# A change to a kernel

A Trainium2 kernel in raw Bass. Each change is traced through the code before it is run; then its result is given, and at the end why.

## The inputs

The reference program's inputs, by name, type and shape:

~~~text
x: float32 [128, 128, 128]
adj: float32 [128, 128, 128]
nodemask: float32 [128, 128]
L0_gnn_W1: float32 [5, 128, 256]
L0_gnn_b1: float32 [5, 256]
L0_gnn_W2: float32 [5, 256, 128]
L0_gnn_b2: float32 [5, 128]
L0_gnn_fusion_w: float32 [5]
L0_ffn_Wg: float32 [8, 128]
L0_ffn_bg: float32 [8]
L0_ffn_W1: float32 [8, 512, 128]
L0_ffn_b1: float32 [8, 512]
L0_ffn_W2: float32 [8, 128, 512]
L0_ffn_b2: float32 [8, 128]
L1_gnn_W: float32 [128, 128]
L1_gnn_b: float32 [128]
L1_ffn_sW1: float32 [128, 128]
L1_ffn_sb1: float32 [128]
L1_ffn_sW2: float32 [128, 128]
L1_ffn_sb2: float32 [128]
L1_ffn_sW3: float32 [128, 128]
L1_ffn_sb3: float32 [128]
L1_ffn_eW1: float32 [4, 128, 128]
L1_ffn_eb1: float32 [4, 128]
L1_ffn_eW2: float32 [4, 128, 64]
L1_ffn_eb2: float32 [4, 64]
L1_ffn_eW3: float32 [4, 64, 128]
L1_ffn_eb3: float32 [4, 128]
L1_ffn_gW: float32 [128, 4]
L1_ffn_gb: float32 [4]
~~~

## The kernel

This version passes the check below. Parts that the changes do not touch are left out, as marked.

~~~python
import numpy as np
import concourse.bass as bass
from concourse import mybir
from contextlib import ExitStack
F32 = mybir.dt.float32
F16 = mybir.dt.float16
F32R = mybir.dt.float32r
I32 = mybir.dt.int32
U16 = mybir.dt.uint16
ALU = mybir.AluOpType
ACT = mybir.ActivationFunctionType
AX = mybir.AxisListType
P = 128
B = 128
N = P
D = P
R = 4
# ... lines 18 to 37 left out
E1 = 4
KV = 97
# ... lines 40 to 42 left out
def consts():
# ... lines 44 to 49 left out
    before = (i[:, None] < i[None, :]).astype(np.float32)
# ... lines 51 to 55 left out
        np.broadcast_to(np.arange(P, dtype=np.float32), (P, P)),
# ... lines 57 to 62 left out
        np.broadcast_to(np.arange(P, dtype=np.float32), (P, P)),
        np.broadcast_to(np.arange(NCOL, dtype=np.float32), (P, NCOL)),
    ], axis=1).astype(np.float16)
    selp = np.zeros((2 * R * E1, R, 2, P), np.float32)
    for k in range(R):
        for e in range(E1):
            selp[k * E1 + e::R * E1, k, e // 2, (e % 2) * 64:(e % 2) * 64 + 64] = 1
    return cf, ch, sel, selp
# ... lines 71 to 75 left out
def build(nc, x_tok, x_grp, a_grp, w_grp, fus, wg, bg, w_exp, a_t, w_gcn, b_gcn, mask_t,
# ... lines 77 to 82 left out
    with top:
        def alloc(ctx, name, shape, dt=F32):
            return ctx.enter_context(nc.sbuf_tensor(name, shape, dt))
        def bank(ctx, name, shape, dt=F32):
            return ctx.enter_context(nc.psum_tensor(name, shape, dt))
        def sem(name):
            return top.enter_context(nc.semaphore(name))
# ... lines 90 to 135 left out
        with ExitStack() as ctx:
# ... lines 137 to 198 left out
            with nc.Block() as block:
# ... lines 200 to 233 left out
                def _(pool):
# ... lines 235 to 237 left out
                    plus = ident.unsqueeze(1).to_broadcast([P, R, P])
# ... lines 239 to 325 left out
                def _(dve):
                    nc.vector.memset(ones[:, :], 1.0).then_inc(set_, 1)
                    dve.wait_ge(c_loaded, 48)
                    nc.vector.reduce_max(fm[:, 0:1], fw[:, :], AX.X).then_inc(fus_s, 1)
# ... lines 330 to 332 left out
                    nc.vector.reduce_sum(fm[:, 1:2], fe[:, :], AX.X).then_inc(fus_s, 1)
# ... lines 334 to 336 left out
                    nc.vector.tensor_scalar(fw[:, :], fe[:, :], fm[:, 2:3], None, ALU.mult).then_inc(fus_s, 1)
                    dve.wait_ge(fus_s, 5)
                    for g in range(len(GROUPS)):
                        a = sum(GB[:g])
                        last = nc.vector.tensor_copy(wb[:, a:a + GB[g]], fw[:, g:g + 1].to_broadcast([P, GB[g]]))
# ... lines 342 to 344 left out
                    def body(i, p, first, middle, back):
# ... lines 346 to 352 left out
                        if middle:
                            dve.wait_ge(y_done, j)
                            nc.vector.tensor_tensor(ys[:, :, :], p_y[:, :, :],
                                                    dinv[q][:, :].unsqueeze(2).to_broadcast([P, R, D]), ALU.mult)\
# ... lines 357 to 365 left out
                        if back:
                            dve.wait_ge(z_done, j - 1)
                            nc.vector.tensor_tensor(zs[:, :, :], p_z[:, :, :],
                                                    dinv[p][:, :].unsqueeze(2).to_broadcast([P, R, D]), ALU.mult)\
                              .then_inc(zs_ready, 1)
                        if first:
# ... lines 372 to 377 left out
                            nc.vector.tensor_scalar(nz[p][:, :], nz[p][:, :], -1.0, 1.0, ALU.mult, ALU.add)\
                              .then_inc(dinv_s, 1)
                        if middle:
# ... lines 381 to 383 left out
                            nc.vector.tensor_scalar(wdi[q][:, :], dinv[q][:, :], wb[:, bass.ds(j - 1, 1)], None,
                                                    ALU.mult)
                            nc.vector.tensor_scalar(b2w[q][:, :], wj[q][:, GWID - D:GWID], wb[:, bass.ds(j - 1, 1)],
                                                    None, ALU.mult).then_inc(b2_s, 1)
                        if first:
                            dve.wait_ge(dinv_s, 3 * j + 1)
                            dve.wait_ge(root_done, j + 1)
                            nc.vector.tensor_tensor(dinv[p][:, :], nz[p][:, :], root[p][:, R:2 * R], ALU.mult)\
                              .then_inc(dinv_s, 1)
                            dve.wait_ge(dinv_s, 3 * j + 2)
                            nc.vector.tensor_tensor(dsc[p][:, :], dinv[p][:, :], root[p][:, 0:R], ALU.mult)\
                              .then_inc(dinv_s, 1)
                            dve.wait_ge(dinv_s, 3 * j + 3)
                            for k in range(R):
                                last = nc.vector.tensor_scalar(xs[p][:, k, :], xg[p][:, k, :], mv[p][:, k, 0:1],
                                                               dsc[p][:, k:k + 1], ALU.subtract, ALU.mult)
                            last.then_inc(xs_ready, 1)
                        if back:
                            dve.wait_ge(o_done, j - 1)
                            dve.wait_ge(b2_s, j - 1)
                            for k in range(R):
                                last = nc.vector.scalar_tensor_tensor(os_[p][:, k, :], p_o[:, k, :],
                                                                      wdi[p][:, k:k + 1], b2w[p][:, :],
                                                                      ALU.mult, ALU.add)
# ... lines 408 to 414 left out
        with ExitStack() as ctx:
# ... lines 416 to 449 left out
            with nc.Block() as block:
# ... lines 451 to 545 left out
                def _(dve):
# ... lines 547 to 550 left out
                    def body(i, p, first, second, third, last_):
# ... lines 552 to 554 left out
                        if third:
                            dve.wait_ge(root_done, j - 1)
                            nc.vector.scalar_tensor_tensor(nb[p][:, :], mv[p][:, :, 0], -1.0, root[p][:, :],
                                                           ALU.mult, ALU.mult).then_inc(nb_ready, 1)
# ... lines 559 to 575 left out
                        if first:
                            dve.wait_ge(an_loaded[p], 8 * i + 16)
                            dve.sem_inc(passed, 1)
                            nc.vector.tensor_reduce(part[:, bass.ds(j, 1), :].rearrange("p a n -> p (a n)"),
                                                    an[p][:, :, :].rearrange("p m n -> p n m"), AX.X, ALU.add)\
                              .then_inc(deg_ready, 1)
                        if last_:
                            dve.wait_ge(lg_done, j - 2)
                            nc.vector.tensor_tensor(lg[:, bass.ds(RG * (j - 3), RG), :],
                                                    p_lg[:, 0:RG * E0].rearrange("p (b e) -> p b e", e=E0),
                                                    bgs[:, :].unsqueeze(1).to_broadcast([P, RG, E0]), ALU.add)\
                              .then_inc(lg_ready, 1)
                    turns4(dve, NB, body)
        with ExitStack() as ctx:
# ... lines 590 to 636 left out
            with nc.Block() as block:
                @block.gpsimd
                def _(pool):
                    pool.wait_ge(deg_safe, 1)
                    nc.gpsimd.tensor_tensor(dis_g[:, :], deg[:, :], mhalf[:, 0:1].to_broadcast([P, N]), ALU.pow)\
# ... lines 642 to 678 left out
                def _(dve):
# ... lines 680 to 684 left out
                    pri = cf[:, CF_PRI:CF_PRI + E0].unsqueeze(1).to_broadcast([P, B, E0])
                    flat = lambda t: t[:, :, :].rearrange("p b e -> p (b e)")
                    step(nc.vector.tensor_reduce(deg[:, :], part[:, :, :].rearrange("p j n -> p n j"), AX.X, ALU.add))
                    nc.vector.tensor_scalar(deg[:, :], deg[:, :], 1.0, 1e-8, ALU.add, ALU.add).then_inc(deg_safe, 1)
                    src = lg
                    for k in range(2):
                        step(nc.vector.tensor_reduce(top_s[k][:, :], src[:, :, :], AX.X, ALU.max))
                        step(nc.vector.tensor_tensor(wide[:, :, :], src[:, :, :],
                                                     top_s[k][:, :].unsqueeze(2).to_broadcast([P, B, E0]),
                                                     ALU.is_equal))
                        step(nc.vector.tensor_tensor(wide[:, :, :], wide[:, :, :], pri, ALU.mult))
                        step(nc.vector.tensor_reduce(pm[:, :], wide[:, :, :], AX.X, ALU.max))
                        step(nc.vector.tensor_tensor(mask[k][:, :, :], wide[:, :, :],
                                                     pm[:, :].unsqueeze(2).to_broadcast([P, B, E0]), ALU.is_equal))
                        if k == 0:
                            step(nc.vector.scalar_tensor_tensor(flat(lg), flat(mask[0]), BIG, flat(lg),
                                                                ALU.mult, ALU.add))
# ... lines 702 to 705 left out
                    step(nc.vector.tensor_copy(iota_l[:, :, :],
                                               ch[:, CH_I:CH_I + P].unsqueeze(2).to_broadcast([P, P, TB])))
                    dve.wait_ge(tot_done, 1)
                    nc.vector.tensor_copy(tot[:, :], p_tot[:, 0:E0]).then_inc(tot_ready, 1)
                    nc.vector.tensor_tensor(tu[:, :, :], p_tot[:, 0:E0].unsqueeze(2).to_broadcast([P, E0, B]),
                                            ch[:, CH_U:CH_U + P].unsqueeze(1).to_broadcast([P, E0, B]), ALU.mult)\
# ... lines 712 to 717 left out
                    step(nc.vector.tensor_tensor(b8[:, :, :], ntl[:, :].unsqueeze(1).to_broadcast([P, E0, E0]),
                                                 cf[:, CF_B8:CF_B8 + E0 * E0].rearrange("p (a b) -> p a b", b=E0),
                                                 ALU.mult))
                    step(nc.vector.tensor_reduce(base[:, :], b8[:, :, :], AX.X, ALU.add))
                    nc.vector.tensor_tensor(end[:, :], base[:, :], ntl[:, :], ALU.add)
                    step(nc.vector.tensor_scalar(base_r[:, :], base[:, :], float(TILE), None, ALU.mult))
                    step(nc.vector.tensor_tensor(tge[:, :, :],
                                                 cf[:, CF_J:CF_J + NTP].unsqueeze(2).to_broadcast([P, NTP, E0]),
                                                 end[:, :].unsqueeze(1).to_broadcast([P, NTP, E0]), ALU.is_ge))
                    step(nc.vector.tensor_reduce(tex[:, :], tge[:, :, :], AX.X, ALU.add))
                    step(nc.vector.tensor_scalar(texp[:, :], tex[:, :], float(E0 - 1), None, ALU.min))
                    for hb in range(2):
                        dve.wait_ge(rank_done, hb + 1)
                        e = slice(hb * E0 // 2, (hb + 1) * E0 // 2)
                        step(nc.vector.tensor_tensor(posf[:, e, :], p_rank[:, e, :],
                                                     base_r[:, e].unsqueeze(2).to_broadcast([P, E0 // 2, B]), ALU.add))
                    for k in range(2):
                        step(nc.vector.tensor_tensor(wide[:, :, :], mask[k][:, :, :],
                                                     posf[:, :, :].rearrange("p e b -> p b e"), ALU.mult))
                        step(nc.vector.tensor_reduce(pos_f[:, k, :], wide[:, :, :], AX.X, ALU.add))
# ... lines 738 to 746 left out
                    step(nc.vector.tensor_tensor(prob[:, 1, :], dif[:, :], prob[:, 0, :], ALU.mult))
                    iota_c = ch[:, CH_H:CH_H + NCOL]
                    for m in range(B // TB):
                        if m >= 2:
                            dve.wait_ge(hot_used, m - 1)
                        for k in range(2):
                            nc.vector.tensor_tensor(lc[m % 2][:, k, :, :], iota_l[:, :, :],
                                                    lo_h[:, k, TB * m:TB * m + TB].unsqueeze(1)
                                                    .to_broadcast([P, P, TB]), ALU.is_equal)
                        for t in range(TB):
                            b = TB * m + t
                            for k in range(2):
                                last = nc.vector.tensor_scalar(hh[m % 2][:, t, k, :], iota_c, hi_f[:, k, b:b + 1],
                                                               cf[:, CF_C + b:CF_C + b + 1], ALU.is_equal, ALU.mult)
# ... lines 761 to 773 left out
        w1 = alloc(top, "w1", [P, E1, P])
        w2 = alloc(top, "w2", [P, E1, P // 2])
        w3 = alloc(top, "w3", [P, 2, D])
        be = alloc(top, "be", [P, E1 + 2])
        vraw = alloc(top, "vraw", [KV, R, D])
        gws = alloc(top, "gws", [P, E1])
        gbs = alloc(top, "gbs", [P, E1])
        selraw = alloc(top, "selraw", [2 * R * E1, R, 2, P])
        c_loaded = sem("l_consts_loaded")
        NC = 13
        with ExitStack() as ctx:
# ... lines 785 to 819 left out
            with nc.Block() as block:
                @block.sync
                def _(sp):
                    for dst, src in ((wgcn[:, :], w_gcn), (bgcn[:, :], b_gcn), (maskt[:, :], mask_t),
                                     (ws[:, :], w_s), (bs[:, :], b_s), (w1[:, :, :], e_w1), (w2[:, :, :], e_w2),
                                     (w3[:, :, :], e_w3), (be[:, :], b_e), (vraw[:, :, :], b_out),
                                     (gws[:, :], gw), (gbs[:, :], gb), (selraw[:, :, :, :], selp_d)):
# ... lines 827 to 966 left out
                    def take_1(j, p, w):
                        nc.vector.tensor_copy(bc[p][:, :], w[:, WW:EW])
                        take(j, p, w, 0, w1_ready)
                    def x_lo(j, p):
                        dve.wait_ge(xh_ready, j + 1)
                        nc.vector.tensor_tensor(xl[p][:, :], p_x[:, :, :].rearrange("p r d -> p (r d)"),
                                                xh[p][:, :].bitcast(F32), ALU.subtract).then_inc(xl_ready, 1)
                    def h_lo(j, c):
                        dve.wait_ge(hh_ready, HC * j + c + 1)
                        nc.vector.tensor_tensor(hl[:, c, :], hr[c % 2][:, :], hh[:, c, :].bitcast(F32), ALU.subtract)\
                          .then_inc(hl_ready, 1)
                    def rows(j, p):
                        dve.wait_ge(y_done, j + 1)
                        nc.vector.tensor_scalar(yt[p][:, :], p_y[p][:, :], bc[p][:, HC:HC + 1], None,
                                                ALU.add).then_inc(yt_ready, 1)
                    def turn(i, p, after, before):
                        j = i + p
                        q = 1 - p
                        if after and before:
                            w = of_tile(j + 1)
                        h_lo(j, 0)
                        if before:
                            rows(j - 1, q)
                        if after and before:
                            dve.wait_ge(yt_ready, j)
                            take_1(j + 1, q, w)
                        h_lo(j, 1)
                        if after:
                            x_lo(j + 1, q)
                        h_lo(j, 2)
                        if after and before:
                            take(j + 1, q, w, 1, w2_ready)
                        h_lo(j, 3)
                    for t in range(2):
                        w = of_tile(t)
                        take_1(t, t, w)
                        take(t, t, w, 1, w2_ready)
                    x_lo(0, 0)
                    turn(0, 0, True, False)
                    turn(0, 1, True, True)
                    with dve.Fori(2, NTP - 3, 2) as i:
                        turn(i, 0, True, True)
                        turn(i, 1, True, True)
                    turn(NTP - 2, 0, True, True)
                    turn(NTP - 2, 1, False, True)
                    rows(NTP - 1, 1)
# ... lines 1013 to 1019 stand in the diff
            yg = [alloc(ctx, f"yg{p}", [P, 2, R, D]) for p in range(2)]
            idx = [alloc(ctx, f"idx{p}", [P, 2, R], I32) for p in range(2)]
            st = [alloc(ctx, f"st_l{k}", [P, R, 6]) for k in range(2)]
            mv = [alloc(ctx, f"mv_l{k}", [P, R, 2]) for k in range(2)]
            pre = [alloc(ctx, f"pre_l{k}", [P, R]) for k in range(2)]
            root = [alloc(ctx, f"root_l{k}", [P, R]) for k in range(2)]
            rd = alloc(ctx, "rd", [P, R])
            nbm = alloc(ctx, "nbm", [P, R])
            nb = [alloc(ctx, f"nb{k}", [P, R]) for k in range(2)]
            xn = [alloc(ctx, f"xn{k}", [P, R, D]) for k in range(2)]
            agt = alloc(ctx, "agt", [P, W])
            x4t = alloc(ctx, "x4t", [P, W])
            x4h = alloc(ctx, "x4h", [P, W], F32R)
            x4l = alloc(ctx, "x4l", [P, W], F32R)
            w1h = alloc(ctx, "w1h", [P, E1 + 1, P], F32R)
            w1l = alloc(ctx, "w1l", [P, E1 + 1, P], F32R)
            gr = alloc(ctx, "gr", [P, R, D])
            hs = [alloc(ctx, f"hs{k}", [P, W]) for k in range(2)]
            he = [alloc(ctx, f"he{e}", [P, W]) for e in range(E1)]
            rp = [alloc(ctx, f"rp{k}", [P, W]) for k in range(2)]
            rc = [alloc(ctx, f"rc{k}", [P, W]) for k in range(2)]
            cw = alloc(ctx, "cw", [P, R, E1])
            cws = alloc(ctx, "cws", [P, P // (R * E1), R, E1], F32R)
            cwt = alloc(ctx, "cwt", [KV, P], F32R)
            outx = [alloc(ctx, f"outx{p}", [P, R, D]) for p in range(2)]
            sm = [alloc(ctx, f"sm{k}", [P, R, E1]) for k in range(6)]
            sv = [alloc(ctx, f"sv{k}", [P, R]) for k in range(8)]
            p_h = [bank(ctx, f"p_lh{k}", [P, W]) for k in range(2)]
            p_ta = bank(ctx, "p_ta", [P, R, D])
            p_tb = bank(ctx, "p_tb", [P, R, D])
            p_lg = bank(ctx, "p_llg", [P, 512])
            p_cb = [bank(ctx, f"p_cb{k}", [P, R, D]) for k in range(2)]
            p_out = bank(ctx, "p_out", [P, R, D])
            flat = lambda t: t[:, :, :].rearrange("p r d -> p (r d)")
            set_ = sem("l_set")
            v_s = sem("l_v_s")
            sum_done = sem("l_sum_done")
            cw_s = sem("l_cw_s")
            a_loaded = pair("l_a_loaded")
            gathered = pair("l_gathered")
            idx_ready = sem("l_idx_ready")
            a_ready = sem("l_a_ready")
            x2_ready = sem("l_x2_ready")
            pre_ready = [sem(f"l_pre_ready{k}") for k in range(2)]
            root_done = [sem(f"l_root_done{k}") for k in range(2)]
            nb_ready = [sem(f"l_nb_ready{k}") for k in range(2)]
            ln = [sem(f"l_norm_steps{k}") for k in range(2)]
            x3_ready = sem("l_x3_ready")
            rd_s = sem("l_rd_steps")
            weigh = sem("l_weigh_steps")
            sx = sem("l_router_steps")
            xn_ready = [sem(f"l_xn_ready{k}") for k in range(2)]
            ag_done = sem("l_ag_done")
            agt_ready = sem("l_agt_ready")
            t4_done = sem("l_t4_done")
            x4t_ready = sem("l_x4t_ready")
            x4h_ready = sem("l_x4h_ready")
            x4l_ready = sem("l_x4l_ready")
            w1_s = sem("l_w1_s")
            hl_done = sem("l_hl_done")
            gr_ready = sem("l_gr_ready")
            lg_done = sem("l_lg_done")
            d_ready = sem("l_d_ready")
            exp_done = sem("l_exp_done")
# ... lines 1084 to 1089 stand in the diff
            rc_ready = sem("l_rc_ready")
            out_done = sem("l_out_done")
            out_ready = sem("l_out_ready")
            stored = pair("l_stored")
            SX = 17
            with nc.Block() as block:
                @block.sync
                def _(sp):
                    def load(j, p):
                        sp.dma_start(at[p][:, :, :], a_t[:, bass.ds(R * j, R), :]).then_inc(a_loaded[p], 16)
                    def body(i, p, complete, norm, aggregate, hidden, finish):
                        j = i + p
                        if complete and aggregate:
                            sp.wait_ge(ag_done, j - 1)
                        if complete:
                            load(j, p)
                        if finish:
                            sp.wait_ge(out_ready, j - 2)
                            sp.dma_start(out.rearrange("b n d -> n b d")[:, bass.ds(R * (j - 4), R), :],
                                         outx[p][:, :, :]).then_inc(stored[p], 16)
                    turns5(sp, NB, body)
                    for p in range(2):
                        sp.wait_ge(stored[p], 8 * NB + 1)
                @block.gpsimd
                def _(pool):
                    def rows(j, p, c, ks):
                        for k in ks:
                            pool.indirect_dma_start(
                                out=yg[p][:, c, k, :], out_offset=None, in_=y_d,
                                in_offset=bass.IndirectOffsetOnAxis(ap=idx[p][:, c, k:k + 1], axis=0))\
                                .then_inc(gathered[p], 16)
                    def roots(n, k):
                        pool.wait_ge(pre_ready[k], n)
                        nc.gpsimd.tensor_tensor(root[k][:, :], pre[k][:, :], mhalf[:, 0:R], ALU.pow)\
                          .then_inc(root_done[k], 1)
                    def body(i, p, complete, norm, aggregate, hidden, finish):
                        j = i + p
                        q = 1 - p
                        more = complete and not (isinstance(j, int) and j == NB - 1)
                        if more:
                            pool.wait_ge(idx_ready, j + 2)
                            if norm:
                                pool.wait_ge(x2_ready, 2 * j)
                            pool.sem_inc(passed, 1)
                            rows(j + 1, q, 0, range(R))
                        if complete:
# ... lines 1136 to 1139 left out
                            roots(j - 1, 1)
                        if more:
                            rows(j + 1, q, 1, range(R // 2, R))
                    pool.wait_ge(idx_ready, 1)
                    rows(0, 0, 0, range(R))
                    rows(0, 0, 1, range(R))
                    turns5(pool, NB, body)
                @block.scalar
                def _(act):
                    act.sem_inc(stored[0], 1)
                    act.sem_inc(stored[1], 1)
                    act.wait_ge(set_, 2)
                    def relu(c, u, dst, bias):
                        act.wait_ge(h_done, 8 * c + u + 1)
                        nc.scalar.activation(dst, p_h[u % 2][:, :], ACT.Relu, bias=bias).then_inc(h_ready, 1)
                    def normalise(b, k, scale):
                        act.wait_ge(nb_ready[k], b + 1)
                        act.sem_inc(passed, 1)
                        for r in range(R):
                            last = nc.scalar.activation(
                                xn[k][:, r, :], xtok[:, bass.ds(R * b + r, 1), :].rearrange("p a d -> p (a d)"),
                                ACT.Identity, scale=scale[:, r:r + 1], bias=nb[k][:, r:r + 1])
                        last.then_inc(xn_ready[k], 1)
                    def body(i, p, complete, norm, aggregate, hidden, finish):
                        j = i + p
                        c = j - 3
                        if finish:
                            act.wait_ge(rc_ready, 2 * j - 7)
                            relu(j - 4, 5, rp[0][:, :], be[:, E1:E1 + 1])
                        if hidden:
                            act.wait_ge(t4_done, j - 2)
                            nc.scalar.activation(x4t[:, :], flat(p_tb), ACT.Copy).then_inc(x4t_ready, 1)
                            act.wait_ge(x4t_ready, j - 2)
                            nc.scalar.activation(x4h[:, :], x4t[:, :], ACT.Copy).then_inc(x4h_ready, 1)
                        if aggregate:
                            act.wait_ge(ag_done, j - 1)
                            nc.scalar.activation(agt[:, :], flat(p_ta), ACT.Copy).then_inc(agt_ready, 1)
                        if finish:
                            relu(j - 4, 6, rp[1][:, :], be[:, E1 + 1:E1 + 2])
                            relu(j - 4, 7, hs[1][:, :], bs[:, 1:2])
                        if aggregate:
                            act.wait_ge(hl_done, j - 1)
                            act.sem_inc(passed, 1)
                            for k in range(R):
                                last = nc.scalar.activation(gr[:, k, :], p_tb[:, k, :], ACT.Relu,
                                                            scale=dm[:, bass.ds(R * (j - 2) + k, 1)])
                            last.then_inc(gr_ready, 1)
                        if hidden:
                            relu(c, 0, he[0][:, :], be[:, 0:1])
                        if finish:
                            act.wait_ge(ct_done, j - 3)
                            nc.scalar.activation(cwt[0:3 * R * E1, :], p_ta[0:3 * R * E1, 0, :], ACT.Copy)\
                              .then_inc(cwt_ready, 1)
                        if hidden:
                            relu(c, 1, he[1][:, :], be[:, 1:2])
                            act.wait_ge(d_ready, 2 * j - 5)
                            nc.scalar.activation(sm[1][:, :, :], sm[1][:, :, :], ACT.Exp).then_inc(exp_done, 1)
                        if norm:
                            normalise(j - 1, 0, rd)
                        if hidden:
                            relu(c, 2, he[2][:, :], be[:, 2:3])
                            relu(c, 3, he[3][:, :], be[:, 3:4])
                            act.wait_ge(d_ready, 2 * j - 4)
                            nc.scalar.activation(sv[4][:, :], sv[4][:, :], ACT.Exp).then_inc(exp_done, 1)
                        if aggregate:
                            normalise(j - 2, 1, root[1])
                        if hidden:
                            relu(c, 4, hs[0][:, :], bs[:, 0:1])
                    turns5(act, NB, body)
                @block.tensor
                def _(pe):
                    def product(c, u, mms):
                        pe.wait_ge(h_ready, 8 * c + u + 1)
                        for dst, lhs, rhs in mms:
                            last = nc.tensor.matmul(dst, lhs, rhs, start=True, stop=True)
                        last.then_inc(h_done, 1)
                    def up(c, e):
                        dst = p_h[e % 2][:, :]
                        pe.wait_ge(h_ready, 8 * c + e + 1)
                        nc.tensor.matmul(dst, w1h[:, e, :], x4h[:, :], start=True, stop=False)
                        nc.tensor.matmul(dst, w1l[:, e, :], x4h[:, :], start=False, stop=False)
                        if e == 0:
                            pe.wait_ge(x4l_ready, c + 1)
                        nc.tensor.matmul(dst, w1h[:, e, :], x4l[:, :], start=False, stop=True).then_inc(h_done, 1)
                    def second(c, u, pair_):
                        a = 2 * pair_
                        product(c, u, [(p_h[u % 2][0:64, :], w2[:, a, :], he[a][:, :]),
# ... lines 1227 to 1237 stand in the diff
                        if hidden:
                            pe.wait_ge(xn_ready[1], j - 2)
                            for k in range(R):
                                last = nc.tensor.transpose(p_tb[:, k, :], xn[1][:, k, :], ident)
                            last.then_inc(t4_done, 1)
                        if aggregate:
                            pe.wait_ge(xn_ready[0], j - 1)
                            pe.wait_ge(a_ready, j - 1)
                            for k in range(R):
                                last = nc.tensor.matmul(p_ta[:, k, :], xn[0][:, k, :], at[p][:, k, :],
                                                        start=True, stop=True)
                            last.then_inc(ag_done, 1)
                        if finish:
                            second(c - 1, 6, 1)
                            product(c - 1, 7, [(p_h[1][:, :], ws[:, P:2 * P], hs[0][:, :])])
                        if hidden:
                            pe.wait_ge(x4t_ready, j - 2)
                            if finish:
                                pe.wait_ge(sx, SX * (j - 4) + 1)
                            for k in range(R):
                                last = nc.tensor.matmul(p_lg[:, k * E1:(k + 1) * E1], x4t[:, k * P:(k + 1) * P],
                                                        gws[:, :], start=True, stop=True)
                            last.then_inc(lg_done, 1)
                        if aggregate:
                            pe.wait_ge(agt_ready, j - 1)
                            for k in range(R):
                                last = nc.tensor.matmul(p_tb[:, k, :], agt[:, k * P:(k + 1) * P], wg1[:, :],
                                                        start=True, stop=True)
                            last.then_inc(hl_done, 1)
                        if hidden:
                            pe.wait_ge(x4h_ready, j - 2)
                            up(c, 0)
                        if finish:
                            pe.wait_ge(cw_ready, j - 3)
                            nc.tensor.transpose(p_ta[:, 0, :],
                                                cws[:, :, :, :].rearrange("p c r e -> p (c r e)").bitcast(F32),
                                                ident).then_inc(ct_done, 1)
                        if hidden:
                            up(c, 1)
                        if finish:
                            spread(j, 0)
                        if hidden:
                            up(c, 2)
# ... lines 1281 to 1286 stand in the diff
                                nc.tensor.matmul(p_out[:, k, :], hs[1][:, k * P:(k + 1) * P], ws[:, 2 * P:3 * P],
                                                 start=False, stop=False)
                        if hidden:
                            up(c, 3)
                        if finish:
                            for u in range(2):
                                pe.wait_ge(rc_ready, 2 * j - 6 + u)
                                for k in range(R):
                                    last = nc.tensor.matmul(p_out[:, k, :], rc[u][:, k * P:(k + 1) * P], w3[:, u, :],
                                                            start=False, stop=(u == 1 and k == R - 1))
                            last.then_inc(out_done, 1)
                        if hidden:
                            up(c, E1)
                            second(c, 5, 0)
                    pe.wait_ge(v_s, 1)
                    nc.tensor.matmul(p_out[:, 0, :], outx[1][:, 0, :], wgcn[:, :], start=True, stop=True)\
                      .then_inc(sum_done, 1)
                    pe.wait_ge(set_, 5)
                    turns5(pe, NB, body)
                @block.vector
                def _(dve):
                    dve.sem_inc(h_ready, 2)
                    dve.sem_inc(out_ready, 1)
                    dve.sem_inc(rc_ready, 1)
                    for p in range(2):
                        last = nc.vector.tensor_copy(idx[p][:, :, :], pos_i[:, :, R * p:R * p + R])
                        last.then_inc(idx_ready, 1)
                    nc.vector.memset(outx[1][:, 0, :], 1.0)
                    nc.vector.memset(outx[0][:, 0, :], 0.0).then_inc(v_s, 1)
                    dve.wait_ge(v_s, 1)
# ... lines 1317 to 1323 stand in the diff
                    for a, b in ((32, 64), (96, 97)):
                        hi = vout[a:b, :, :].bitcast(F32)
                        nc.vector.tensor_tensor(vout[a:b, :, :], vraw[a:b, :, :], hi, ALU.subtract)\
                          .then_inc(set_, 1)
                    dve.wait_ge(sum_done, 1)
                    nc.vector.tensor_tensor(wg1[:, :], bgcn[:, :], p_out[:, 0, :], ALU.subtract).then_inc(v_s, 1)
                    dve.wait_ge(v_s, 3)
                    nc.vector.scalar_tensor_tensor(wg1[:, :], wg1[:, :], 1.0 / D, wgcn[:, :], ALU.mult, ALU.add)\
                      .then_inc(set_, 1)
                    nc.vector.tensor_copy(w1h[:, 0:E1, :], w1[:, :, :])
                    nc.vector.tensor_copy(w1h[:, E1, :], ws[:, 0:P]).then_inc(w1_s, 1)
                    dve.wait_ge(w1_s, 1)
                    nc.vector.tensor_tensor(w1l[:, 0:E1, :], w1[:, :, :], w1h[:, 0:E1, :].bitcast(F32), ALU.subtract)
                    nc.vector.tensor_tensor(w1l[:, E1, :], ws[:, 0:P], w1h[:, E1, :].bitcast(F32), ALU.subtract)\
                      .then_inc(set_, 1)
                    pri = cf[:, CF_PRI + E0 - E1:CF_PRI + E0].unsqueeze(1).to_broadcast([P, R, E1])
                    over = lambda v: v[:, :].unsqueeze(2).to_broadcast([P, R, E1])
                    row = lambda b, r: xtok[:, bass.ds(R * b + r, 1), :].rearrange("p a d -> p (a d)")
                    def largest(src, v):
                        return nc.vector.tensor_reduce(v[:, :], src[:, :, :], AX.X, ALU.max)
                    def same(dst, src, v):
                        return nc.vector.tensor_tensor(dst[:, :, :], src[:, :, :], over(v), ALU.is_equal)
                    def times(dst, src, w):
                        return nc.vector.tensor_tensor(dst[:, :, :], src[:, :, :], w, ALU.mult)
                    def body(i, p, complete, norm, aggregate, hidden, finish):
                        j = i + p
                        q = 1 - p
                        b = j - 2
                        c = j - 3
                        def router(ins):
                            ins.then_inc(sx, 1)
                        def after(n):
                            dve.wait_ge(sx, SX * c + n)
                        def choice(k, r):
                            ins = nc.vector.scalar_tensor_tensor(row(j, r), yg[p][:, k, r, :],
                                                                 prob[:, k, bass.ds(R * j + r, 1)], row(j, r),
                                                                 ALU.mult, ALU.add)
                            if r == R - 1:
                                ins.then_inc(x2_ready, 1)
                        def stats(n, k, r):
                            ins = nc.vector.bn_stats(st[k][:, r, :], row(n, r))
                            if r == R - 1:
                                ins.then_inc(ln[k], 1)
                        def averages(n, k):
                            dve.wait_ge(ln[k], 2 * n + 1)
                            dve.sem_inc(passed, 1)
# ... lines 1370 to 1380 left out
                        if norm:
                            dve.wait_ge(root_done[0], j)
                            dve.wait_ge(xn_ready[0], j - 1) if aggregate else None
                            nc.vector.tensor_tensor(rd[:, :], root[0][:, :], dis[:, bass.ds(R * (j - 1), R)], ALU.mult)\
# ... lines 1385 to 1388 left out
                        if norm:
                            dve.wait_ge(rd_s, 2 * j - 1)
                            nc.vector.scalar_tensor_tensor(nbm[:, :], mv[0][:, :, 0], -1.0, rd[:, :],
                                                           ALU.mult, ALU.mult).then_inc(rd_s, 1)
                        if complete:
                            choice(0, 3)
                            dve.wait_ge(x2_ready, 2 * j + 1)
                            dve.sem_inc(passed, 1)
                            choice(1, 0)
                        if norm:
                            dve.wait_ge(rd_s, 2 * j)
                            nc.vector.tensor_tensor(nb[0][:, :], nbm[:, :], dis[:, bass.ds(R * (j - 1), R)], ALU.add)\
                              .then_inc(nb_ready[0], 1)
                        if complete:
                            choice(1, 1)
                            choice(1, 2)
                            choice(1, 3)
                            if not (isinstance(j, int) and j >= NB - 2):
                                nc.vector.tensor_copy(idx[p][:, :, :], pos_i[:, :, bass.ds(R * (j + 2), R)])\
                                  .then_inc(idx_ready, 1)
                        if norm:
                            dve.wait_ge(a_loaded[q], 8 * i + 16 if p else 8 * i)
                            nc.vector.tensor_tensor(at[q][:, :, :], at[q][:, :, :],
                                                    ident.unsqueeze(1).to_broadcast([P, R, P]), ALU.add)\
                              .then_inc(a_ready, 1)
                        if hidden:
                            dve.wait_ge(x4h_ready, j - 2)
                            nc.vector.tensor_tensor(x4l[:, :], x4t[:, :], x4h[:, :].bitcast(F32), ALU.subtract)\
                              .then_inc(x4l_ready, 1)
                        if complete:
                            dve.wait_ge(x2_ready, 2 * j + 2)
                            dve.sem_inc(passed, 1)
                            for r in range(R):
                                stats(j, 0, r)
                        if hidden:
                            dve.wait_ge(lg_done, j - 2)
                            router(nc.vector.tensor_tensor(sm[0][:, :, :],
                                                           p_lg[:, 0:R * E1].rearrange("p (r e) -> p r e", e=E1),
                                                           gbs[:, :].unsqueeze(1).to_broadcast([P, R, E1]), ALU.add))
                        if complete:
                            averages(j, 0)
                        if hidden:
                            after(1)
                            router(largest(sm[0], sv[0]))
                        if complete:
                            variance(j, 0)
                        if hidden:
# ... lines 1436 to 1441 stand in the diff
                            batch = xtok[:, bass.ds(R * b, R), :]
                            nc.vector.tensor_tensor(batch, batch, gr[:, :, :], ALU.add).then_inc(x3_ready, 1)
                        if aggregate:
                            dve.wait_ge(x3_ready, j - 1)
                            dve.sem_inc(passed, 1)
                            for r in range(R):
                                stats(b, 1, r)
                        if hidden:
                            dve.wait_ge(exp_done, 2 * j - 5)
                            router(nc.vector.tensor_reduce(sv[1][:, :], sm[1][:, :, :], AX.X, ALU.add))
                        if aggregate:
                            averages(b, 1)
                        if hidden:
                            after(3)
                            router(nc.vector.reciprocal(sv[1][:, :], sv[1][:, :]))
                        if aggregate:
                            variance(b, 1)
                        if hidden:
                            after(4)
                            router(times(sm[2], sm[1], over(sv[1])))
                            after(5)
                            router(largest(sm[2], sv[2]))
                            after(6)
                            router(same(sm[4], sm[2], sv[2]))
                            after(7)
                            router(times(sm[4], sm[4], pri))
                        if finish:
                            dve.wait_ge(h_ready, 8 * j - 24)
                            dve.wait_ge(cb_done, 2 * j - 7)
                            nc.vector.tensor_tensor(rc[0][:, :], rp[0][:, :], flat(p_cb[0]), ALU.mult)\
                              .then_inc(rc_ready, 1)
                        if hidden:
                            after(8)
                            router(largest(sm[4], sv[7]))
                        if finish:
                            dve.wait_ge(h_ready, 8 * j - 23)
                            dve.wait_ge(cb_done, 2 * j - 6)
                            nc.vector.tensor_tensor(rc[1][:, :], rp[1][:, :], flat(p_cb[1]), ALU.mult)\
                              .then_inc(rc_ready, 1)
                        if hidden:
                            after(9)
                            router(same(sm[3], sm[4], sv[7]))
                            after(10)
                            router(nc.vector.scalar_tensor_tensor(flat(sm[2]), flat(sm[3]), BIG, flat(sm[2]),
                                                                  ALU.mult, ALU.add))
                            after(11)
                            router(largest(sm[2], sv[3]))
# ... lines 1489 to 1492 left out
                        if aggregate:
                            dve.wait_ge(root_done[1], j - 1)
                            nc.vector.scalar_tensor_tensor(nb[1][:, :], mv[1][:, :, 0], -1.0, root[1][:, :],
                                                           ALU.mult, ALU.mult).then_inc(nb_ready[1], 1)
                        if hidden:
# ... lines 1498 to 1508 left out
                            nc.vector.tensor_tensor(sv[6][:, :], sv[4][:, :], sv[5][:, :], ALU.mult)\
# ... lines 1510 to 1515 left out
                        if finish:
# ... lines 1517 to 1521 left out
                        if hidden:
                            dve.wait_ge(cw_s, 2 * j - 5)
                            if finish:
                                dve.wait_ge(ct_done, j - 3)
# ... lines 1526 to 1531 left out
def layout(x, adj, nodemask, L0_gnn_W1, L0_gnn_b1, L0_gnn_W2, L0_gnn_b2, L0_gnn_fusion_w, L0_ffn_Wg, L0_ffn_bg,
# ... lines 1533 to 1559 left out
        np.zeros((P, E0, 1), f)], axis=2)
    b_out = np.zeros((KV, R, D), f)
    for k in range(R):
        for c in range(3):
            b_out[(c * R + k) * E1:(c * R + k + 1) * E1, k, :] = L1_ffn_eb3
        b_out[2 * 32, k, :] = b_out[3 * 32, k, :] = L1_ffn_sb3
    cf, ch, sel, selp = consts()
    return {
# ... lines 1568 to 1576 left out
        "cf_d": cf, "ch_d": ch, "sel_d": sel, "selp_d": selp,
# ... lines 1578 to 1590 left out
~~~

## The check

Each version is built for the chip and then run in the instruction-level simulator with its race detector on. The run must end, and the outputs must be finite and agree with the reference within bounds. A version can fail by a data race, a semaphore race, a deadlock, NaN or inf, wrong values, a read of memory that it has not written, or a refusal by the build. The simulator fills memory that was never written with NaN and refuses most reads of bytes that still belong to an earlier tile. The race detector takes semaphore waits and drains, with what follows from them, as order. Queue order serves between TensorE's matmuls and transposes, except in the row-tile case below; on another engine it does not order a compute instruction's write after an earlier compute instruction's read, whatever the distance. It also counts as data races, when nothing orders them, two engines on one PSUM bank and 32-partition quadrant, reads included; two matmuls from different row tiles of one tiling mode into one bank and quadrant; and two Pool instructions in which different Q7 cores both read or both write the same 16 partitions, the cores being counted from each operand's start partition. A wait on an engine's compute instruction covers its earlier compute instructions. Most reads of SBUF or PSUM bytes last written under another tensor's name are refused, padding included.

## Change 1, to the kernel above

~~~diff
--- before.py
+++ after.py
@@ -1013,7 +1013,9 @@
         with ExitStack() as ctx:
             NB = B // R
             vout = alloc(ctx, "vout", [KV, R, D], F32R)
-            selp = alloc(ctx, "selp", [2 * R * E1, R, 2, P], F32R)
+            selp = alloc(ctx, "selp", [2 * R * E1, 2, P], F32R)
+            own = alloc(ctx, "own", [2 * R * E1, R])
+            cwd = alloc(ctx, "cwd", [2 * R * E1, R, P], F32R)
             wg1 = alloc(ctx, "wg1", [P, D])
             dm = alloc(ctx, "dm", [P, B])
             at = [alloc(ctx, f"at{p}", [P, R, P]) for p in range(2)]
@@ -1084,6 +1086,7 @@
             cw_ready = sem("l_cw_ready")
             ct_done = sem("l_ct_done")
             cwt_ready = sem("l_cwt_ready")
+            cwd_ready = sem("l_cwd_ready")
             cb_done = sem("l_cb_done")
             h_done = sem("l_h_done")
             h_ready = sem("l_h_ready")
@@ -1227,11 +1230,9 @@
                                        (p_h[u % 2][64:128, :], w2[:, a + 1, :], he[a + 1][:, :])])
                     def spread(j, pair_):
                         if pair_ == 0:
-                            pe.wait_ge(cwt_ready, j - 3)
-                        for k in range(R):
-                            last = nc.tensor.matmul(p_cb[pair_][:, k, :], selp[:, k, pair_, :], cwt[0:2 * R * E1, :],
-                                                    start=True, stop=True)
-                        last.then_inc(cb_done, 1)
+                            pe.wait_ge(cwd_ready, j - 3)
+                        nc.tensor.matmul(flat(p_cb[pair_]), selp[:, pair_, :], flat(cwd),
+                                         start=True, stop=True).then_inc(cb_done, 1)
                     def body(i, p, complete, norm, aggregate, hidden, finish):
                         j = i + p
                         c = j - 3
@@ -1281,6 +1282,7 @@
                         if finish:
                             spread(j, 1)
                             pe.wait_ge(out_ready, j - 3)
+                            pe.wait_ge(cwt_ready, j - 3)
                             nc.tensor.matmul(flat(p_out), cwt[:, :], flat(vout), start=True, stop=False)
                             pe.wait_ge(h_ready, 8 * j - 22)
                             for k in range(R):
@@ -1317,7 +1319,10 @@
                     nc.vector.tensor_copy(cwt[:, :], outx[1][0:KV, 0, :])
                     nc.vector.tensor_copy(cws[:, :, :, :].rearrange("p c r e -> p (c r e)"), outx[0][:, 0, :])\
                       .then_inc(set_, 1)
-                    nc.vector.tensor_copy(selp[:, :, :, :], selraw[:, :, :, :])
+                    nc.vector.tensor_reduce(selp[:, :, :], selraw[:, :, :, :].rearrange("q r a p -> q a p r"),
+                                            AX.X, ALU.max)
+                    nc.vector.tensor_reduce(own[:, :], selraw[:, :, :, :].rearrange("q r a p -> q r (a p)"),
+                                            AX.X, ALU.max)
                     nc.vector.tensor_tensor(dm[:, :], dis[:, :], maskt[:, :], ALU.mult)
                     nc.vector.tensor_copy(vout[:, :, :], vraw[:, :, :]).then_inc(v_s, 1)
                     dve.wait_ge(v_s, 2)
@@ -1436,6 +1441,13 @@
                             after(2)
                             nc.vector.tensor_tensor(sm[1][:, :, :], sm[0][:, :, :], over(sv[0]), ALU.subtract)\
                               .then_inc(d_ready, 1)
+                        if finish:
+                            dve.wait_ge(ct_done, j - 3)
+                            nc.vector.tensor_tensor(cwd[:, :, :],
+                                                    p_ta[0:2 * R * E1, 0, :].unsqueeze(1)
+                                                    .to_broadcast([2 * R * E1, R, P]),
+                                                    own[:, :].unsqueeze(2).to_broadcast([2 * R * E1, R, P]),
+                                                    ALU.mult).then_inc(cwd_ready, 1)
                         if aggregate:
                             dve.wait_ge(gr_ready, j - 1)
                             dve.sem_inc(passed, 1)
~~~

### Trace

1. The diff, in order.
 - Allocation: `selp` shrinks from [32, R, 2, P] to [32, 2, P] F32R. New are `own` [32, R] F32 and `cwd` [32, R, P] F32R.
 - Semaphore: `cwd_ready` is new.
 - `spread`: four matmuls per bank become one, [32,128] by [32,512] into `p_cb[pair_]`. The wait moves from `cwt_ready` to `cwd_ready`.
 - PE body: `pe.wait_ge(cwt_ready, j - 3)` now stands before the `p_out` matmul that reads `cwt`.
 - DVE setup: `selp` and `own` come from max reductions of `selraw`.
 - DVE body: under `finish`, a wait on `ct_done` and a multiply reading PSUM `p_ta[0:32, 0, :]` and writing `cwd`.

2. Space. `selp` goes from 4096 to 1024 bytes per partition; `own` adds 16 and `cwd` 2048. The sum falls by 1008 bytes, so space is no concern.

3. Are the setup values right? `selp[k * E1 + e::R * E1, k, e // 2, ...] = 1` means row q = 16c + 4k + e holds ones only at r = k, in pair e // 2 and half e % 2. The max over r, "q r a p -> q a p r", keeps exactly that half-row mask. The max over (a p) gives own[q, r] = 1 where r = k and 0 elsewhere. The input has the partition and three free dims. Values 0 and 1 are exact in F32R.

4. Does the new product match the old? Old: bank column (k, n) = sum over q of selp[q, k, pair, m] * cwt[q, n]. New: sum over q of selp[q, pair, m] * own[q, k] * ct[q, n]. The mask own selects q with its own k, so the sums agree. The output is 512 fp32, one 2 KiB bank, with M = 128 and K = 32 from partition 0. Both operands are F32R. The multiply has one PSUM tensor and one SBUF tensor, which is legal for VectorE.

5. Are `selp` and `own` ready at first use? The reductions precede `vout` copy `.then_inc(v_s, 1)`, and `dve.wait_ge(v_s, 2)` covers them for DVE's later read of `own`. Further `set_` increments follow, and `pe.wait_ge(set_, 5)` precedes the PE loop. `selraw` is read at the same place as before; its load wait is in left-out lines.

6. Can the new `dve.wait_ge(ct_done, j - 3)` deadlock? Take j = 4, the first finish turn: DVE needs `ct_done` 1. PE reaches the transpose after `second(c - 1, 6, 1)`, product 7, the `x4t` logits, the `wg1` matmuls and `up(c, 0)`. `up(1, 0)` needs `h_ready` 9, that is 2 initial plus 7 relus, units 0 to 6 of chunk 0. Unit 5 needs `rc_ready` 1, from the initial increment. It also needs `x4l_ready` 2, which DVE issues before the new block in this turn. `cw_ready` 1 belongs to chunk 0, handled in turn 3. ACT gives `agt_ready` without needing anything behind the new block. So the transpose completes. At j = 20 the values are 17 for `ct_done`, 33 for `rc_ready`, with the same structure. In the last turn `hidden` is off and the chain is shorter. DVE is held longer, but nothing cycles.

7. Is `cwd` overwritten while PE reads it? The two matmuls of turn j-1 increment `cb_done` to 2(j-1) - 6 = 2j - 8. DVE waited for exactly that in turn j-1, at `dve.wait_ge(cb_done, 2 * j - 6)`, before it wrote `rc[1]`. At j = 5 the value is 2, both matmuls of turn 4. The write-after-read is ordered.

8. Is `p_ta` overwritten while DVE reads it? The next writer is PE's `p_ta` aggregation in turn j+1, or in the last turns, with `aggregate` off, its next transpose. PE has passed `pe.wait_ge(cwd_ready, j - 3)` in `spread(j, 0)` by then, so DVE's read is complete. ACT's read is covered likewise by the moved `cwt_ready` wait, which is still in turn j.

9. Which other engine touches the `p_ta` bank at this moment? `p_ta` is [P, R, D] fp32, 2048 bytes, one bank. ACT under `finish` does `act.wait_ge(ct_done, j - 3)` and then `nc.scalar.activation(cwt[0:3 * R * E1, :], p_ta[0:3 * R * E1, 0, :], ACT.Copy)`, reading partitions 0 to 47, quadrants 0 and 1. DVE's new read is partitions 0 to 31, quadrant 0, of the same bank. Both start on the same event, `ct_done` = 1 at j = 4. The Trainium skill's PSUM page says that even a ScalarE read together with a VectorE read in one bank and quadrant raises a collision, and the check counts it.

10. Does some chain put ACT's read before DVE's? DVE would have to wait, directly or through another engine's waits, on something ACT increments at or after the `cwt` copy. Before the new block in turn j the printed DVE waits are `root_done`, `x4h_ready`, `lg_done`, `x2_ready`, `a_loaded` and `sx`. `x4h_ready` j-2 comes from early in ACT's turn, ahead of the copy. `gr_ready` j-1 also precedes the copy, and DVE waits on it only after the new block. `xn_ready[0]` j-1 is from the previous turn. `ct_done` is PE's transpose, which does not wait for the copy of its own turn. `exp_done` is waited on after the block. No chain.

11. Does some chain put DVE's read first? Between the new block and its only increment, `cwd_ready`, the consumer is PE in `spread(j, 0)`. ACT's copy stands after `relu(c, 0, ...)`, which waits `h_done` from `up(c, 0)`; PE issues that before the transpose. ACT waits on `d_ready` 2j-5 only after the copy, and DVE increments it before the new read anyway. `rc_ready` 2j-7 is from turn j-1. So nothing holds ACT's copy behind DVE's multiply. The two reads are unordered on every finish turn, and the same event releases both.

12. Could left-out DVE lines order them? Lines 1370 to 1388 stand at the top of the turn, before DVE's wait for this turn's `x4l` work. PE's transpose needs `x4l_ready` of this turn, and ACT's copy needs the transpose. A wait up there on this turn's copy would be a cycle in the middle turns, so none can exist.

13. Weighing. Arithmetic, shapes, space, liveness and the reuse of `cwd` hold. The fault is the pair of reads of `p_ta` bank, quadrant 0, by VectorE and ScalarE, both gated only by `ct_done`, first at j = 4. The forecast is that the race detector reports a PSUM bank conflict there.

Verdict before the run: it fails with a data race (chance of passing: 4 in 100).

### Result

The version failed with a data race.

~~~text
PsumBankConflict: PSUM bank conflict (core 0): DVE READ(p_ta) and the earlier Activation READ(p_ta) both use PSUM bank 2, partitions 0-31, and nothing orders them: the earlier instruction is Activation instruction #997 and engine DVE is only synchronized with Activation instructions through #990.
Prior Instruction I-3854 : ACT Activation wait:S[l_ct_done]>=R[Activation_tmp_3845] out=[dt.float32r@cwt_set:[[128, 48], [1, 128]]] in=[dt.float32@p_ta_set:[[512, 48], [1, 128]], 0, 1, 0] func=ActivationFunctionType.Copy  update:S[l_cwt_ready]++1
Current Instruction I-5391 : DVE TensorTensor wait:S[l_ct_done]>=R[DVE_tmp_5376] out=[dt.float32r@cwd_set:[[512, 32], [1, 512]]] in=[dt.float32@p_ta_set:[[512, 32], [0, 4], [1, 128]], dt.float32@own_set:[[4, 32], [1, 4], [0, 128]]] op=AluOpType.mult  update:S[l_cwd_ready]++1
~~~

## Trying a fix

Steps 9 to 11 found this fault: DVE I-5391 and Activation I-3854 (#997) read `p_ta`, bank 2, partitions 0-31, both behind `l_ct_done`; DVE follows Activation only through #990. DVE must wait on `cwt_ready`, the copy's increment; it already carries `ct_done`.

~~~diff
--- before.py
+++ after.py
@@ -1443,5 +1443,5 @@
                               .then_inc(d_ready, 1)
                         if finish:
-                            dve.wait_ge(ct_done, j - 3)
+                            dve.wait_ge(cwt_ready, j - 3)
                             nc.vector.tensor_tensor(cwd[:, :, :],
                                                     p_ta[0:2 * R * E1, 0, :].unsqueeze(1)
~~~

The multiply now starts after ACT's copy, and through that copy after PE's transpose. The risk is a cycle. Before the copy, ACT needs `rc_ready` 2j-7 from the turn before and, through PE's `up(c, 0)`, `x4l_ready`, which DVE raises ahead of the block. `gr` precedes the copy too, so none closes. Reuse of `cwd` and `p_ta` is unchanged. Left-out lines and a second hidden fault weigh little. Chance of passing: 91 in 100.

The patched version passed the check.

The pass confirms that ordering DVE's multiply behind ACT's copy closes the conflict without a deadlock; it proves nothing of a chip, on which the patched version was not run. It cures the fault and gives up the overlap of DVE's later work with ACT's earlier work. An untried place is the multiply's source, `cwt` behind the same wait. "`rc_ready` 2j-7 from the turn before" fails at j = 4, where the setup increment supplies it.

## Why change 1 failed

The deciding rule is in the check and the Trainium skill's PSUM page: two engines on one bank and 32-partition quadrant must be ordered, reads included. In the kernel before the change, ACT's copy was the only printed reader of that transpose. DVE's `ct_done` wait stood late in the turn and no printed line there reads `p_ta`.

A chip would be harmed too if the reads overlap: the skill reports `PSUM_COLLISION` for ScalarE-read with VectorE-read, with mostly wrong data for the readers. This kernel on a chip: not run.

The trace in hindsight. The forecast was right, by the right cause; steps 9, 10 and 11 decide it.

Step 10 is false in "the printed DVE waits are `root_done`, `x4h_ready`, `lg_done`, `x2_ready`, `a_loaded` and `sx`": `xn_ready[0]`, which the step names later, `rd_s` and `ln` are also waited on before the block. The printed `rd_s` and `ln` increments are DVE's own, so the finding stands.

Step 13 is false in "both gated only by `ct_done`": ACT's copy also queues behind `relu(c, 0, ...)` and its `h_done` wait when `hidden` holds. For the same reason step 9's "Both start on the same event" and step 11's "the same event releases both" are too strong: both reads wait on `ct_done`, but ACT's has more in front of it. Step 11 is also false at j = 4 in "`rc_ready` 2j-7 is from turn j-1": there the setup increment supplies it. The two reads stay unordered all the same.

Step 12 argued about left-out lines, and its "Lines 1370 to 1388 stand at the top of the turn" does not hold for all of them: the body of `variance` is left out too, and `variance(j, 0)` runs after the `x4l` work and just before the new block, where the cycle argument does not reach. The result settles that the left-out lines give no order. The message does not give the turn, so "first at j = 4" is likely.

The patched version waits at the same place for a later event and still ends, which supports step 6's finding of no deadlock, in the simulator.

To carry over. When a change brings a second engine to a PSUM bank and 32-partition quadrant, as reader or writer and at whatever address in it, check that some chain of waits puts one engine's access after the other's has completed. A shared wait on the producer does not by itself order two reads of one bank and quadrant, and unordered they are a conflict.
